# A change to a kernel

A Trainium2 kernel in raw Bass. Each change is traced through the code before it is run; then its result is given, and at the end why.

## The inputs

The reference program's inputs, by name, type and shape:

~~~text
x: float32 [3125, 256]
src: int32 [103125]
dst: int32 [103125]
edge_type_500: int32 [103125]
L0_gnn_mask_embed: float32 [256]
L0_gnn_Wl: float32 [3, 256, 256]
L0_gnn_Wr: float32 [3, 256, 256]
L0_gnn_b: float32 [3, 256]
L0_gnn_gamma: float32 [3, 256]
L0_gnn_beta: float32 [3, 256]
L0_gnn_rmean: float32 [3, 256]
L0_gnn_rvar: float32 [3, 256]
L0_ffn_gate_w: float32 [256, 16]
L0_ffn_gate_b: float32 [16]
L0_ffn_w1: float32 [16, 256, 512]
L0_ffn_b1: float32 [16, 512]
L0_ffn_w2: float32 [16, 512, 256]
L0_ffn_b2: float32 [16, 256]
L0_ffn_gamma: float32 [256]
L0_ffn_beta: float32 [256]
L1_gnn_relation_emb: float32 [500, 256]
L1_gnn_msg_w: float32 [4, 64, 64]
L1_gnn_msg_b: float32 [4, 64]
L1_gnn_upd_w: float32 [4, 64, 64]
L1_gnn_upd_b: float32 [4, 64]
L1_gnn_gate_w: float32 [1, 256]
L1_gnn_gate_b: float32 [1]
L1_ffn_Wr: float32 [256, 8]
L1_ffn_br: float32 [8]
L1_ffn_ln_g: float32 [8, 256]
L1_ffn_ln_b: float32 [8, 256]
L1_ffn_W1: float32 [8, 256, 1024]
L1_ffn_b1: float32 [8, 1024]
L1_ffn_W2: float32 [8, 1024, 256]
L1_ffn_b2: float32 [8, 256]
~~~

## The kernel

This version passes the check below. Parts that the changes do not touch are left out, as marked.

~~~python
from contextlib import ExitStack, contextmanager
import numpy as np
import concourse.bass as bass
from concourse import mybir
ALU = mybir.AluOpType
ACT = mybir.ActivationFunctionType
AX = mybir.AxisListType
F32 = mybir.dt.float32
BF16 = mybir.dt.bfloat16
I32 = mybir.dt.int32
I16 = mybir.dt.int16
F8 = mybir.dt.float8e4
U32 = mybir.dt.uint32
P = 128
N, E, D = 3125, 103125, 256
NT = -(-N // P)
TAIL = N - (NT - 1) * P
NP = NT * P
KD = D // P
J = 5
NJ = NT // J
EPS = 1e-5
EDGE_TILES = -(-E // (4 * P)) * 4
EDGE_ROWS = EDGE_TILES * P + 1024
# ... lines 25 to 28 left out
G = 2
GE = G * P
GROUPS = groups_for(NT, GE)
SW = 16
STRIPS = -(-N // SW)
SPANS = 8
DEEP = 5
LARGEST = DEEP * P
CODES = NT * SW
BATCH_S, BATCHES_S = 7, 28
WIDE = 512
assert BATCH_S * BATCHES_S == STRIPS and CODES <= 512 and GROUPS <= WIDE and STRIPS <= 256
BLOCK = 2 * P
BLOCKS = EDGE_TILES * P // BLOCK
EDGES_AT = NT - 1
PARTS, PER_PART = 101, 4
EVEN = PARTS // 16 * 16
SLOTS, BANKS, LAG, HOT = 12, 6, 2, 6
HALVES, PER_HALF = 2 * BLOCKS, 2 * PER_PART
# ... lines 48 to 53 left out
RT = -(-RELATIONS // P)
# ... lines 55 to 65 left out
        self.engine, self.sem, self.base, self.n = engine, sem, 0, 0
# ... lines 67 to 90 left out
    def sb(self, name, shape, dt=F32):
        return self.ctx.enter_context(self.nc.sbuf_tensor(name, shape, dt))
    def ps(self, name, shape, dt=F32):
        return self.ctx.enter_context(self.nc.psum_tensor(name, shape, dt))
    def sem(self, name):
        self.sems.append(self.ctx.enter_context(self.nc.semaphore(name)))
        return self.sems[-1]
# ... lines 98 to 103 left out
        self.room, self.size, self.at = room, size, 0
    def sb(self, name, shape, dt=F32):
        count = int(np.prod(shape[1:]))
        words = count if dt in (F32, I32) else -(-count // 2)
        assert self.at + words <= self.size, (name, self.at, words)
        ap = self.room[0:shape[0], self.at:self.at + words]
        self.at += words
        if dt != F32:
            ap = ap.bitcast(dt)
        ap = ap[:, 0:count]
        if len(shape) == 3:
            ap = ap.rearrange("p (a b) -> p a b", a=shape[1])
        elif len(shape) == 4:
            ap = ap.rearrange("p (a b d) -> p a b d", a=shape[1], b=shape[2])
        return ap
# ... lines 119 to 123 left out
    c.before = c.sb("before", [P, P])
# ... lines 125 to 154 left out
def prepare_edges(nc, c, I, edges, records, r_table, relation_rows, room):
    bits = SW.bit_length() - 1
# ... lines 157 to 160 left out
    with Core(nc) as k:
# ... lines 162 to 164 left out
        rel, raw, prod = k.sb("rel", [P, RT, W1]), k.sb("rel_raw", [P, RT, D]), k.sb("rel_prod", [P, RT, D])
        gw, gb, gate = k.sb("rel_gw", [P, D]), k.sb("rel_gb", [P, 1]), k.sb("rel_gate", [P, RT])
# ... lines 167 to 188 left out
        before = k.ps("edges_before", [P, 512])
        total = k.ps("edges_total", [P, 512])
        s_edges, s_link, s_rec, s_stored, s_falls, s_fell, s_flag, s_iota, s_count, s_prefix, s_pos, s_order, s_gate = (
# ... lines 192 to 194 left out
        s_clear, s_rel_in, s_gates, s_sigmoid, s_rel, s_wide, s_none, s_alive, s_x = (k.sem(f"prep_{x}") for x in (
            "clear", "rel_in", "gates", "sigmoid", "rel", "wide", "none", "alive", "x"))
        with nc.Block() as block:
            @block.sync
            def _(sp):
# ... lines 200 to 210 left out
                sp.dma_start(relation_rows[last_row:EDGE_ROWS, :].rearrange("(p k) c -> p k c", p=P), none_rows[:, :, :]).then_inc(s_stored, 16)
# ... lines 212 to 215 left out
                sp.wait_ge(s_rel, 1)
                sp.dma_start(r_table.rearrange("(t p) d -> p t d", p=P), rel[:, :, :]).then_inc(s_stored, 16)
                sp.wait_ge(s_stored, 80)
            @block.scalar
            def _(act):
                act.wait_ge(s_gates, 1)
                nc.scalar.activation(gate[:, :], gate[:, :], ACT.Sigmoid).then_inc(s_sigmoid, 1)
# ... lines 223 to 226 left out
            def _(pe):
# ... lines 228 to 231 left out
                nc.tensor.matmul(total[:, 0:STRIPS], c.ones[:, :], counts[:, 0:STRIPS], start=True, stop=True).then_inc(s_prefix, 1)
            @block.vector
            def _(dve):
# ... lines 235 to 249 left out
                v.tensor_scalar(gate[:, :], gate[:, :], gb[:, 0:1], None, ALU.add).then_inc(s_gates, 1)
# ... lines 251 to 319 left out
                v.tensor_tensor(rel[:, :, 0:D], raw[:, :, :], bc(gate[:, :].unsqueeze(2), [P, RT, D]), ALU.mult)
                v.tensor_copy(rel[:, :, D], gate[:, :]).then_inc(s_rel, 1)
            @block.gpsimd
            def _(pool):
# ... lines 324 to 330 left out
                unsorted = pool.value_load(c.flags[0:1, 0:1], min_val=0, max_val=1)
                pool.dma_start(edges[last_row:EDGE_ROWS, :].rearrange("(p k) c -> p (k c)", p=P),
                               given[last_row:EDGE_ROWS, :].rearrange("(p k) c -> p (k c)", p=P)).then_inc(s_copy, 16)
                with pool.If(unsorted):
                    pool.wait_ge(s_pos, 1)
                    with pool.Fori(0, EDGE_TILES // SCAT) as i:
                        pool.tensor_copy(slot_pos[:, :], pos_i[:, bass.ds(i * SCAT, SCAT)]).then_inc(s_gate, 1)
                        pool.tensor_copy(slot_edge[:, :, :], ed[:, bass.ds(i * SCAT, SCAT), :]).then_inc(s_gate, 1)
                        pool.wait_ge(s_gate, i * 4 + 2)
                        pool.sem_inc(s_gate, 1)
# ... lines 341 to 344 left out
                        pool.sem_inc(s_gate, 1)
# ... lines 346 to 352 left out
def edge_blocks(nc, c, loads, relation):
    bits = P.bit_length() - 1
    with Core(nc) as k:
# ... lines 356 to 358 left out
        at = k.sb("eb_at", [1, 3, EDGES_AT], I32)
# ... lines 360 to 368 left out
        src_out = k.sb("eb_src", [P, HALVES + EDGES_AT], I32)
        near_out = k.sb("eb_near", [P, HALVES + EDGES_AT])
# ... lines 371 to 374 left out
        s_lists, s_link, s_row, s_near, s_turn, s_spread, s_out, s_saved, s_more, s_pick = (k.sem(f"eb_{x}") for x in (
            "lists", "link", "row", "near", "turn", "spread", "out", "saved", "more", "pick"))
        work = RelationRows(nc, c, k, "re", *relation)
        with nc.Block() as block:
# ... lines 379 to 382 left out
            def _(act):
                work.store(act, 0, work.pairs)
                work.stored(act)
            @block.sync
            def _(sp):
                rows_of = c.lists.rearrange("a (n b e) -> a n b e", n=PARTS, b=PER_HALF)
                for parts in (slice(0, EVEN), slice(EVEN, PARTS)):
                    for a in range(2):
                        sp.dma_start(both[parts, a, :, :], rows_of[a, parts, :, :]).then_inc(s_lists, 16)
                sp.wait_ge(s_lists, 64)
# ... lines 393 to 399 stand in the diff
                sp.dma_start(c.tab["b_src_d"], src_out[:, :]).then_inc(s_saved, 16)
                sp.dma_start(c.tab["b_near_d"], near_out[:, :]).then_inc(s_saved, 16)
                sp.wait_ge(s_tables, 1)
                for name in ("g_base", "g_start", "g_tile"):
                    sp.dma_start(c.tab[name + "_d"], c.tab[name][:, :]).then_inc(s_saved, 16)
                sp.wait_ge(s_saved, 16 * 7)
                sp.wait_ge(s_more, 16 * len(loads))
            @block.vector
# ... lines 408 to 414 stand in the diff
                st.link(v.tensor_copy(row_of[:, 1, :], at[:, 2, :]))
                v.tensor_scalar(row_of[:, 1, :], row_of[:, 1, :], 0.0, float(1 << 21), ALU.is_equal, ALU.mult).then_inc(s_row, 1)
                dve.wait_ge(s_lists, 64)
                st.link(v.tensor_copy(first_i[:, 0, :], both[:, 1, :, 0]))
                st.link(v.tensor_scalar(first_i[:, 1, :], first_i[:, 0, :], bits, None, ALU.arith_shift_right))
                st.link(v.tensor_scalar_min(first_i[:, 1, :], first_i[:, 1, :], NT))
                st.link(v.tensor_copy(base[:, :], first_i[:, 1, :]))
                st.link(v.tensor_scalar_mul(base[:, :], base[:, :], float(P)))
                v.tensor_tensor(near[:, :, :], bc(base[:, :].unsqueeze(2), [PARTS, PER_HALF, P]), both[:, 1, :, :], ALU.subtract).then_inc(s_near, 1)
                dve.wait_ge(s_spread, 1)
# ... lines 425 to 432 left out
                for q in range(4):
                    out = src_out if q < 2 else near_out
                    view = out[:, 0:HALVES].rearrange("p (n b) -> p b n", b=PER_HALF)[:, (q % 2) * PER_PART:(q % 2 + 1) * PER_PART, :]
                    v.tensor_copy(view, turned[:, q, 0:BLOCKS].rearrange("p (b n) -> p b n", b=PER_PART))
                dve.wait_ge(s_turn, 2)
                v.tensor_copy(src_out[:, HALVES:], extra[:, 0:EDGES_AT])
                v.tensor_tensor(near_out[:, HALVES:], shift[:, :], extra[:, 32:32 + EDGES_AT], ALU.subtract).then_inc(s_out, 1)
# ... lines 440 to 445 left out
                st.link(v.tensor_scalar(col_i[:, 1:2], col_i[:, 0:1], size_bits, size_bits, ALU.arith_shift_right, ALU.logical_shift_left))
# ... lines 447 to 454 left out
                v.tensor_scalar_mul(c.tab["g_base"][:, :], cls[:, 0:GROUPS], float(P))
                v.tensor_scalar_mul(c.tab["g_tile"][:, 1:1 + GROUPS], cls[0:1, 0:GROUPS], 1.0)
                v.memset(c.tab["g_tile"][:, 0:1], NT)
                st.link(v.scalar_tensor_tensor(start_f[:, :], c.wide_iota[0:1, 0:GROUPS], float(GE), pos[0:1, 0:GROUPS], ALU.mult, ALU.add))
                v.tensor_scalar_min(c.tab["g_start"][:, :], start_f[:, :], float(EDGE_TILES * P)).then_inc(s_tables, 1)
            @block.tensor
            def _(pe):
# ... lines 462 to 467 left out
                for q in range(4):
                    for b in range(PER_PART):
                        half = (q % 2) * PER_PART + b
                        src = both[:, 0, half, :] if q < 2 else near[:, half, :]
# ... lines 472 to 486 left out
def group_table(v, st, per, per_i, n, size):
    st.link(v.tensor_scalar_add(per[:, 1, 0:n], per[:, 0, 0:n], float(size - 1)))
    st.link(v.tensor_copy(per_i[:, 0, 0:n], per[:, 1, 0:n]))
    bits = size.bit_length() - 1
    st.link(v.tensor_scalar(per_i[:, 1, 0:n], per_i[:, 0, 0:n], bits, bits, ALU.arith_shift_right, ALU.logical_shift_left))
    st.link(v.tensor_copy(per[:, 1, 0:n], per_i[:, 1, 0:n]))
    st.link(v.tensor_tensor(per[:, 4, 0:n], per[:, 0, 0:n], per[:, 1, 0:n], ALU.subtract))
    st.link(v.tensor_scalar_mul(per[:, 1, 0:n], per[:, 1, 0:n], 1.0 / size))
    st.link(v.memset(per[:, 2, 0:n], 0.0))
    st.link(v.tensor_tensor_scan(per[:, 3, 0:n], per[:, 1, 0:n], per[:, 2, 0:n], 0.0, ALU.add, ALU.add))
    st.link(v.tensor_tensor(per[:, 5, 0:n], per[:, 3, 0:n], per[:, 1, 0:n], ALU.subtract))
    st.link(v.tensor_scalar_mul(per[:, 5, 0:n], per[:, 5, 0:n], float(size)))
# ... lines 499 to 504 stand in the diff
        gap = k.sb(f"{name}_gap", [P, HOT, 2, P])
        onehot = k.sb(f"{name}_onehot", [P, HOT, 2, P])
# ... lines 507 to 546 stand in the diff
                    pool.wait_ge(s_sum, (n + 2))
                    pool.sem_inc(s_gate, 1)
# ... lines 549 to 562 stand in the diff
                        return half - HALVES + 1
                    return nc.s_assert_within(dve.value_load(c.tab["b_tile"][0:1, at:at + 1]), 0, NT,
                                              skip_runtime_bounds_check_because="b_tile holds node numbers over 128, clipped to NT")
                def add(n):
                    tiles = [tile_of(2 * (n - LAG) + t) for t in range(2)]
                    dve.wait_ge(s_sum, n + (SLOTS + 2 - LAG))
                    for t in range(2):
                        dve.wait_ge(s_acc, 2 * n + t + BANKS)
                        here = acc[:, bass.ds(tiles[t], 1), 0:used].rearrange("p a d -> p (a d)")
                        v.tensor_tensor(here, here, sums[:, (2 * (n - LAG) + t) % BANKS, 0:used], ALU.add).then_inc(s_acc, 1)
                v.memset(c.tab["b_tile"][:, 0:2 * LAG], NT).then_inc(s_acc, 1)
# ... lines 574 to 583 stand in the diff
                    add(n)
            @block.tensor
            def _(pe):
# ... lines 587 to 602 stand in the diff
    with Core(nc) as k:
        gate, gate_bias = k.sb(f"{name}_gate", [P, KD, ne]), k.sb(f"{name}_gate_bias", [P, ne])
        stats = k.sb(f"{name}_stats", [P, 2, J, 6])
        mean, gap, var, root, rstd, down = (k.sb(f"{name}_{x}", [P, 2, J]) for x in ("mean", "gap", "var", "root", "rstd", "down"))
        xT = k.sb(f"{name}_xT", [P, 2, KD, P])
        x_turns, scores = k.ps(f"{name}_x_turns", [P, 2, 512]), k.ps(f"{name}_scores", [P, 512])
        s_gate, s_link, s_var, s_root, s_down, s_xn, s_xt, s_xT, s_score, s_table = (k.sem(f"{name}_{x}") for x in (
            "gate_in", "link", "var", "root", "down", "xn", "xt", "xT", "score", "table"))
        if update:
            acc, weight, offset = update
            aT, tmp = k.sb(f"{name}_aT", [P, 2, KD, P]), k.sb(f"{name}_tmp", [P, J, D])
            a_turns, product = k.ps(f"{name}_a_turns", [P, 2, 512]), k.ps(f"{name}_product", [P, PRODUCTS, 512])
            s_at, s_aT, s_product, s_used = (k.sem(f"{name}_{x}") for x in ("at", "aT", "product", "used"))
        s_tables = k.sem(f"{name}_tables_in")
        with nc.Block() as block:
            @block.sync
            def _(sp):
                sp.dma_start(gate[:, :, :], gate_w.rearrange("(k p) n -> p k n", p=P), allow_slow_non_contiguous=True).then_inc(s_gate, 16)
                sp.dma_start(gate_bias[:, :], row(gate_b)).then_inc(s_gate, 16)
                for out, src in tables:
                    sp.dma_start(out, src).then_inc(s_tables, 16)
                for i in range(NJ):
                    sp.wait_ge(s_xn, (i + 1) * J)
                    sp.dma_start(xn_table[i * J * P:(i + 1) * J * P, :].rearrange("(t p) d -> p t d", p=P), c.xn[:, i * J:(i + 1) * J, :])\
# ... lines 627 to 631 left out
            def _(pe):
                def turn(t):
                    if t >= 2:
                        pe.wait_ge(s_aT, t - 1)
                    for hf in range(KD):
                        last = nc.tensor.transpose(a_turns[:, t % 2, hf * P:(hf + 1) * P], acc[:, t, hf * P:(hf + 1) * P], c.ident[:, :])
# ... lines 638 to 645 left out
                def turn_rows(t):
# ... lines 647 to 649 left out
                    for hf in range(KD):
                        last = nc.tensor.transpose(x_turns[:, t % 2, hf * P:(hf + 1) * P], c.xn[:, t, hf * P:(hf + 1) * P], c.ident[:, :])
                    last.then_inc(s_xt, 1)
                def score(t):
                    pe.wait_ge(s_xT, t + 1)
                    for hf in range(KD):
                        last = nc.tensor.matmul(scores[:, t * ne:(t + 1) * ne], xT[:, t % 2, hf, :], gate[:, hf, :], start=hf == 0, stop=hf == KD - 1)
                    last.then_inc(s_score, 1)
                pe.wait_ge(s_gate, 32)
# ... lines 659 to 670 left out
            def _(act):
                for n in range(NT + LATE + 1):
                    if update and n < NT:
# ... lines 674 to 676 left out
                        nc.scalar.activation(aT[:, n % 2, :, :].rearrange("p k c -> p (k c)"), a_turns[:, n % 2, 0:D], ACT.Copy).then_inc(s_aT, 1)
                    t = n - LATE - 1
                    if 0 <= t < NT:
# ... lines 680 to 682 left out
                        nc.scalar.activation(xT[:, t % 2, :, :].rearrange("p k c -> p (k c)"), x_turns[:, t % 2, 0:D], ACT.Copy).then_inc(s_xT, 1)
                    i, at = divmod(n - (2 * J - 2), J)
# ... lines 685 to 695 left out
            def _(dve):
# ... lines 697 to 705 left out
                for i in range(NJ):
# ... lines 707 to 724 left out
                    v.scalar_tensor_tensor(var[:, q, :], gap[:, q, :], 0.25, var[:, q, :], ALU.mult, ALU.add).then_inc(s_var, 1)
# ... lines 726 to 743 left out
        at = NT * D
# ... lines 745 to 756 left out
def gnn0_start(nc, c, I, x_dram, room, g, z, folded, relations):
    with Core(nc) as k:
# ... lines 759 to 765 left out
        s_link, s_var, s_root, s_bn, s_bnroot, s_w, s_norm, s_turn, s_hT, s_z, s_hi, s_rest, s_q1, s_q2, s_z0, s_saved = (
# ... lines 767 to 769 left out
        with nc.Block() as block:
# ... lines 771 to 814 left out
            def _(act):
# ... lines 816 to 819 left out
                def parts_of(t):
                    act.wait_ge(s_z, t + 1)
                    nc.scalar.activation(g[:, t, 2 * D:3 * D], dense0[:, t % 2, 0:D], ACT.Copy).then_inc(s_hi, 1)
                    act.wait_ge(s_rest, t + 1)
                    nc.scalar.activation(g[:, t, 0:D], rest[:, :], ACT.Copy).then_inc(s_q1, 1)
                for t in range(NT):
# ... lines 826 to 828 left out
                    nc.scalar.activation(hT[:, t % 2, :, :].rearrange("p k c -> p (k c)"), turns[:, t % 2, 0:D], ACT.Copy).then_inc(s_hT, 1)
# ... lines 830 to 853 left out
            def _(sp):
                work.store(sp, 0, 8)
                sp.wait_ge(s_norm, NT)
                sp.dma_start(z[:, D:2 * D].rearrange("(t p) d -> p t d", p=P), h[:, :, :]).then_inc(s_saved, 16)
                sp.wait_ge(s_w, 4)
                for l in (1, 2):
                    sp.dma_start(folded[l - 1, :, 0:4 * D], f.w[:, l, :, :].rearrange("p k n -> p (k n)")).then_inc(s_saved, 16)
                    sp.dma_start(folded[l - 1, :, 4 * D:5 * D], f.shift[:, l, :]).then_inc(s_saved, 16)
                for b in range(NJ):
                    work.store(sp, 8 + 2 * b, 10 + 2 * b)
                    sp.wait_ge(s_z0, (b + 1) * J)
                    sp.dma_start(z[b * J * P:(b + 1) * J * P, 0:D].rearrange("(t p) d -> p t d", p=P), f.z[:, b * J:(b + 1) * J, :])\
                        .then_inc(s_saved, 16)
                sp.wait_ge(s_saved, 16 * (5 + NJ))
# ... lines 868 to 872 left out
def matrix_and_layers(nc, c, records, m, ga, gb, x1, zh, folded, x_dram, relation):
# ... lines 874 to 876 left out
    with Core(nc) as k:
        Q, R, OWN, BANKS = 4, BATCH_S, DEEP - 2, 3
        rec = k.sb("b_rec", [P, Q, R, DEEP, 4])
        code = k.sb("b_code", [P, Q, 2, R, DEEP])
        at = k.sb("b_at", [P, 2, DEEP, P], BF16)
        gap = k.sb("b_gap", [P, 2, DEEP - OWN, P], BF16)
# ... lines 883 to 908 left out
        acc = k.ps("ly_acc", [P, 2, 512])
        turns, dense = k.ps("ly_turns", [P, 2, D]), k.ps("ly_dense", [P, 2, 512])
        s_rec = [k.sem(f"b_rec{q}") for q in range(Q)]
        s_code, s_gap, s_oh, s_at, s_strip, s_m = (k.sem(f"b_{x}") for x in ("code", "gap", "onehot", "at", "strip", "m"))
        (s_fold, s_sum, s_new, s_turn, s_hT, s_z, s_hi, s_rest, s_q1, s_q2, s_z0, s_link, s_over, s_flag, s_count, s_minus) = (
            k.sem(f"ly_{x}") for x in ("fold", "sum", "new", "turn", "hT", "z", "hi", "rest", "q1", "q2", "z0", "link",
# ... lines 915 to 920 left out
        with nc.Block() as block:
            @block.sync
            def _(sp):
                def records_in(b):
                    starts = [sp.value_load(c.tab["a_start"][0:1, b * R + n:b * R + n + 1], min_val=0, max_val=EDGE_TILES * P) for n in range(R)]
                    if b >= Q:
                        sp.wait_ge(s_oh, (b - Q + 1) * R)
# ... lines 928 to 931 left out
                def tile_in(n):
                    l, d = divmod(n, NT)
                    rows = slice(d * P, (d + 1) * P)
# ... lines 935 to 939 left out
                    if l < 2:
                        sp.dma_start(zin[:, n % 2, :], zh[l][rows, :]).then_inc(s_zin[n % 2], 16)
                    else:
                        sp.dma_start(zin[:, n % 2, 0:D], zh[l][rows, 0:D]).then_inc(s_zin[n % 2], 16)
# ... lines 944 to 978 left out
            def _(pe):
                def strip(n):
                    if n >= BANKS:
                        pe.wait_ge(s_m, n - BANKS + 1)
                    pe.wait_ge(s_at, n + 1)
                    pe.wait_ge(s_oh, n + 1)
# ... lines 985 to 1017 left out
                for n in range(steps):
# ... lines 1019 to 1027 left out
                    if q == PER - 1:
                        last.then_inc(s_sum, 1)
# ... lines 1030 to 1033 left out
                for n in range(NT, 3 * NT):
                    free(n)
                    if n - 1 < 2 * NT:
# ... lines 1037 to 1040 left out
                        add(n, range(DENSE, NT)).then_inc(s_sum, 1)
                    else:
                        add(n, range(NT)).then_inc(s_sum, 1)
# ... lines 1044 to 1046 left out
            def _(act):
                def places(n):
# ... lines 1049 to 1053 left out
                    last.then_inc(s_gap, 1)
                    if n >= 2:
                        act.wait_ge(s_strip, n - 1)
                    act.wait_ge(s_gap, n + 1)
                    nc.scalar.activation(at[:, n % 2, OWN:DEEP, :], gap[:, n % 2, :, :], ACT.Relu, bias=1.0, scale=-1.0).then_inc(s_at, 1)
                def keep(n):
                    act.wait_ge(s_strip, n + 1)
                    nc.scalar.activation(m[:, :, n * SW:(n + 1) * SW],
                                         strips[:, n % BANKS, 0:CODES].rearrange("p (t w) -> p t w", w=SW), ACT.Copy, saturate=False).then_inc(s_m, 1)
                def turned(n):
# ... lines 1064 to 1066 left out
                    nc.scalar.activation(hT[:, n % 2, :, :].rearrange("p k c -> p (k c)"), turns[:, n % 2, :], ACT.Copy).then_inc(s_hT, 1)
                def high(n):
                    act.wait_ge(s_z, n + 1)
                    nc.scalar.activation(g[1 - n // NT][:, n % NT, 2 * D:3 * D], dense[:, n % 2, 0:D], ACT.Copy).then_inc(s_hi, 1)
                def middle(n):
                    act.wait_ge(s_rest, n + 1)
                    nc.scalar.activation(g[1 - n // NT][:, n % NT, 0:D], rest[:, :], ACT.Copy).then_inc(s_q1, 1)
# ... lines 1074 to 1083 left out
                for n in range(NT - 1, 2 * NT):
# ... lines 1085 to 1088 left out
                    if d >= 0:
                        nc.scalar.activation(junk[:, :], m[:, d, :], ACT.Copy, accum_out=c.deg[:, 0, d:d + 1], saturate=False).then_inc(s_count, 1)
# ... lines 1091 to 1095 left out
            def _(dve):
                v, st = nc.vector, Steps(dve, s_link)
                def onehots(n):
# ... lines 1099 to 1114 left out
                    last.then_inc(s_oh, 1)
                def finish(n):
                    l, d = divmod(n, NT)
                    z, own, a, r = zin[:, n % 2, 0:D], zin[:, n % 2, D:2 * D], acc[:, n % 2, :], c.rdeg[:, d:d + 1]
                    dve.wait_ge(s_sum, n + 1)
# ... lines 1120 to 1180 left out
class RelationRows:
    def __init__(self, nc, c, k, name, r_table, out, first, tiles, alone=False, ring=4):
# ... lines 1183 to 1189 left out
        self.s_gate = k.sem(f"{name}_gate")
    def fetch(self, pool, first, upto):
        for q in range(first, upto):
# ... lines 1193 to 1195 left out
            pool.sem_inc(self.s_gate, 1)
# ... lines 1197 to 1205 left out
    def both(self, pool, q):
        self.fetch(pool, q, q + 1)
        if q >= 2:
            pool.sem_inc(self.s_gate, 1)
# ... lines 1210 to 1235 left out
def crowded_gnn0(nc, c, I, edges, h_tables, x1, zh0):
    with Core(nc) as k:
        h, x = k.sb("w_h", [P, NT, D]), k.sb("w_x", [P, NT, D])
        acc = k.sb("w_acc", [P, NT + 1, D + 1])
# ... lines 1240 to 1243 left out
        onehot, rows = k.sb("w_onehot", [P, G, P]), k.sb("w_rows", [P, G, D + 1])
# ... lines 1245 to 1249 left out
        sums, turns, result, counted = (k.ps(f"w_{x}", [P, 512]) for x in ("sums", "turns", "result", "counted"))
# ... lines 1251 to 1254 left out
        s_rows = c.pool_sem("w_rows")
        by_tile = "(t p) d -> p t d"
        with nc.Block() as block:
            @block.sync
            def _(sp):
                crowded = sp.value_load(c.flags[0:1, 1:2], min_val=0, max_val=1)
                with sp.If(crowded):
                    sp.dma_start(h_tables[0][0:NP, :], zh0[0:NP, D:2 * D]).then_inc(s_start, 16)
                    for name in ("g_base", "g_start", "g_tile"):
                        sp.dma_start(c.tab[name][:, :], c.tab[name + "_d"]).then_inc(s_start, 16)
# ... lines 1265 to 1268 left out
                    for layer in range(3):
# ... lines 1270 to 1283 left out
                        sp.dma_start(table[0:NP, :].rearrange(by_tile, p=P), h[:, :, :]).then_inc(s_saved, 16)
                        sp.wait_ge(s_saved, 16 * (layer + 1))
                        sp.sem_inc(s_table, 1)
                    sp.dma_start(c.x[:, :, :], x1[0:NP, :].rearrange(by_tile, p=P)).then_inc(s_saved, 16)
                    sp.wait_ge(s_saved, 64)
            @block.gpsimd
            def _(pool):
                crowded = pool.value_load(c.flags[0:1, 1:2], min_val=0, max_val=1)
                with pool.If(crowded):
                    pool.wait_ge(s_start, 112)
                    for layer in range(3):
                        if layer:
                            pool.wait_ge(s_table, layer)
                        with pool.Fori(0, GROUPS) as g:
                            pool.wait_ge(s_ed, g * 16 + layer * GROUPS * 16 + 16)
                            pool.sem_inc(s_one, 1)
                            for t in range(G):
                                pool.indirect_dma_start(rows[:, t, 0:D], None, h_tables[min(layer, 1)],
                                                        bass.IndirectOffsetOnAxis(ap=ed[:, t, 0:1], axis=0)).then_inc(s_rows, 16)
            @block.vector
            def _(dve):
                v, st = nc.vector, Steps(dve, s_link)
                crowded = dve.value_load(c.flags[0:1, 1:2], min_val=0, max_val=1)
                with dve.If(crowded):
# ... lines 1308 to 1312 left out
                    with dve.Fori(0, EDGE_TILES) as e:
                        dve.wait_ge(s_used, e + 1)
                        v.tensor_scalar(low[:, :], c.iota[:, 0:P], part[:, 0, bass.ds(e, 1)], None, ALU.is_equal)
                        v.tensor_scalar(tile_of[:, :], c.iota[:, 0:NT], part[:, 1, bass.ds(e, 1)], None, ALU.is_equal).then_inc(s_cnt, 1)
# ... lines 1317 to 1319 left out
                    for layer in range(3):
                        st.link(v.memset(acc[:, :, :], 0.0))
                        with dve.Fori(0, GROUPS) as g, st.each(g, GROUPS, 2):
# ... lines 1323 to 1330 left out
                            here = acc[:, bass.ds(tile, 1), :].rearrange("p a d -> p (a d)")
# ... lines 1332 to 1361 left out
            def _(pe):
                crowded = pe.value_load(c.flags[0:1, 1:2], min_val=0, max_val=1)
                with pe.If(crowded):
# ... lines 1365 to 1369 left out
                    for layer in range(3):
                        with pe.Fori(0, GROUPS) as g:
# ... lines 1372 to 1375 left out
                            last.then_inc(s_sum, 1)
# ... lines 1377 to 1396 left out
def experts(nc, c, I, name, ne, nf, tiles, softmax_first, w1, b1, w2, b2, logits, xn_table, norm, act_fn, combine_rows, relation=None, out=None):
    ys = c.dram(f"{name}_ys", [NP + P if out is not None else tiles * P, D])
    with Core(nc) as k:
        weight = k.sb(f"{name}_weight", [P, 2, NT])
        slot = k.sb(f"{name}_slot", [P, 2, NT], I32)
# ... lines 1402 to 1404 left out
def feed_forward(nc, c, name, ne, nf, tiles, softmax_first, logits, w1, b1, w2, b2, norm, act_fn, relation, weight, slot, xn_table, ys, out):
    FC, Q, Y = nf // P, 4, 4 if out is not None else 2
# ... lines 1407 to 1410 left out
    with Core(nc) as k:
# ... lines 1412 to 1443 left out
        rank, total, named_at = pY[0], pY[1], pX[0]
# ... lines 1445 to 1469 left out
        with nc.Block() as block:
# ... lines 1471 to 1479 left out
            def _(sp):
                def first(t, s):
# ... lines 1482 to 1484 left out
                    half = KD * nf // 2
# ... lines 1486 to 1492 left out
                def stored(i, s):
                    sp.wait_ge(s_yb, 2 * i + s + 1)
                    sp.dma_start(ys[bass.ds((i - 1) * (2 * P) + s * P, P), :], yb[:, s, :]).then_inc(s_st[s], 16)
# ... lines 1496 to 1526 left out
                else:
                    for s in range(Y):
                        sp.wait_ge(s_added[s], 16 * (tiles // Y))
                    for n in range(J):
                        rows = slice(n * N // J, (n + 1) * N // J)
                        sp.dma_start(out[rows, :], ys[rows, :]).then_inc(s_copied, 16)
                    sp.wait_ge(s_copied, 16 * J)
            @block.tensor
            def _(pe):
# ... lines 1536 to 1569 left out
                nc.tensor.matmul(total[:, 0:NT * ne], c.ones[:, :], flat, start=True, stop=True).then_inc(s_rank, 1)
# ... lines 1571 to 1597 left out
            def _(act):
# ... lines 1599 to 1601 left out
                for q in range(2):
                    act.wait_ge(s_tiles, q + 1)
                    nc.scalar.activation(named[:, q, :, 1, :], tile_hit[:, q, :, :], ACT.Copy, scale=c.lane[:, 0:1]).then_inc(s_named, 1)
# ... lines 1605 to 1609 left out
                with act.Fori(0, tiles // 2) as i:
                    for s in range(2):
# ... lines 1612 to 1622 left out
                        for f in range(FC):
                            if f % BF == 0:
                                act.wait_ge(s_h, t * HB + f // BF + 1 + 2 * HB)
                            nc.scalar.activation(hT[:, s, f, :], pH[s][:, f * P:(f + 1) * P], act_fn,
                                                 bias=b1s[:, bass.ds(e, 1), f]).then_inc(s_hT, 1)
# ... lines 1628 to 1781 left out
class RowNorm:
    def __init__(self, nc, k, name):
        self.nc = nc
        self.stats, self.mean, self.gap, self.var, self.root, self.rstd = (k.sb(f"{name}_{x}", [P, J] + more) for x, more in (
            ("stats", [6]), ("mean", []), ("gap", []), ("var", []), ("root", []), ("rstd", [])))
# ... lines 1787 to 1790 left out
    def rows(self, dve, v, st, src, dst, n):
# ... lines 1792 to 1800 left out
        v.scalar_tensor_tensor(self.var[:, :], self.gap[:, :], 0.25, self.var[:, :], ALU.mult, ALU.add).then_inc(self.s_var, 1)
# ... lines 1802 to 1806 left out
def gather_results(nc, c, name, k, ys, slot):
# ... lines 1808 to 1810 left out
    def work(pool):
        pool.memset(k.got[:, :, NT - 1, :], 0.0).then_inc(k.s_rest, 1)
        for i in range(NJ):
            if i == NJ - 1:
                pool.wait_ge(k.s_rest, 1)
            for t in range(i * J, i * J + J):
                n = P if t < NT - 1 else TAIL
                for q in range(2):
                    pool.indirect_dma_start(k.got[0:n, q, t, :], None, ys,
                                            bass.IndirectOffsetOnAxis(ap=slot[0:n, q, t:t + 1], axis=0)).then_inc(k.s_got[i], 16)
    return work
def combine_and_norm(nc, c, name, I, ys, weight, slot, xn, h_table):
    with Core(nc) as k:
# ... lines 1824 to 1828 left out
        mean, gap, var, root, rstd, down, rstd_src, down_src = (k.sb(f"{name}_{x}", [P, 2, J]) for x in (
# ... lines 1830 to 1833 left out
        s_saved = [k.sem(f"{name}_saved{q}") for q in range(2)]
        y = k.got[:, 0, :, :]
        with nc.Block() as block:
# ... lines 1837 to 1840 left out
            def _(sp):
                sp.dma_start(g[:, :], row(I["L0_ffn_gamma"])).then_inc(s_gb, 16)
                sp.dma_start(b[:, :], row(I["L0_ffn_beta"])).then_inc(s_gb, 16)
                for i in range(NJ):
                    sp.wait_ge(s_last, i + 1)
                    sp.wait_ge(s_row, (i + 1) * J)
                    sp.dma_start(h_table[i * J * P:(i + 1) * J * P, :].rearrange("(t p) d -> p t d", p=P), out[:, i % 2, :, :])\
                        .then_inc(s_saved[i % 2], 16)
                for q in range(2):
                    sp.wait_ge(s_saved[q], 16 * ((NJ + 1 - q) // 2))
            @block.scalar
            def _(act):
# ... lines 1853 to 1863 left out
                def next_rows(i):
                    act.wait_ge(s_down2, i + 1)
                    if i >= 2:
                        act.wait_ge(s_saved[i % 2], 16 * (i // 2))
# ... lines 1868 to 1886 left out
            def _(dve):
# ... lines 1888 to 1900 left out
                def sum_up(i):
                    dve.wait_ge(k.s_got[i], 16 * 2 * J)
                    for q in range(2):
                        for j in range(J):
                            t = i * J + j
                            to = xn[:, t, :] if q == 0 else y[:, t, :]
                            last = v.scalar_tensor_tensor(y[:, t, :], k.got[:, q, t, :], weight[:, q, t:t + 1], to, ALU.mult, ALU.add)
                        st.link(last)
                    moments(y, 0, i).then_inc(s_var1, 1)
# ... lines 1910 to 1921 left out
                def scale_next(i):
# ... lines 1923 to 1930 left out
                    if i >= 2:
                        dve.wait_ge(s_saved[i % 2], 16 * (i // 2))
# ... lines 1933 to 1979 left out
class Beside:
# ... lines 1981 to 1991 left out
        t, at = divmod(n - self.FIRST - late, self.EVERY)
# ... lines 1993 to 2030 left out
    def scalar(self, act, n):
        nc = self.nc
        if n == self.TABLES + 4:
            act.wait_ge(self.s_turn, 1)
            nc.scalar.activation(self.wT[:, :, :].rearrange("p m d -> p (m d)"), self.turns[:, :], ACT.Copy).then_inc(self.s_turned, 1)
        if n == self.TABLES + 12:
            act.wait_ge(self.s_turn, 2)
            nc.scalar.activation(self.hT[:, :, :].rearrange("p m c -> p (m c)"), self.turns[:, 0:D], ACT.Copy).then_inc(self.s_turned, 1)
        if (t := self.tile(n, 4)) is not None:
            act.wait_ge(self.s_turn, t + 3)
            act.wait_ge(self.s_result, t + 2)
            nc.scalar.activation(self.hT[:, :, :].rearrange("p m c -> p (m c)"), self.turns[:, 0:D], ACT.Copy).then_inc(self.s_turned, 1)
# ... lines 2043 to 2055 left out
def gnn1(nc, c, I, relation_rows, h_table, logits, xn_table):
    with Core(nc) as k:
        acc = k.sb("acc1", [P, NT + 1, D + 1])
        weight, offset = k.sb("g1_weight", [P, KD, D]), k.sb("g1_offset", [P, D])
        with Core(nc) as kk:
# ... lines 2061 to 2064 left out
            beside = Beside(nc, c, kk, wm, bm, wu, bu, weight, offset)
            aggregate(nc, c, "agg_r", h_table, W1, acc, relation_rows, kernels, beside)
        norm_and_gate(nc, c, "ng1", E1, I["L1_ffn_Wr"], I["L1_ffn_br"], logits, xn_table, (acc, weight, offset))
def build(nc, I, out):
    with Core(nc) as c:
# ... lines 2070 to 2075 left out
        relation_rows = c.dram("relation_rows", [EDGE_ROWS, W1])
# ... lines 2077 to 2083 left out
        c.tab = {}
        c.lists = c.dram("edge_lists", [2, EDGE_TILES * P])
        block_tables = {"b_src": ([P, HALVES + EDGES_AT], I32), "b_near": ([P, HALVES + EDGES_AT], F32),
                        "b_tile": ([1, HALVES], I32), "b_start": ([1, EDGES_AT], I32)}
        for name, (shape, dt) in block_tables.items():
            c.tab[name + "_d"] = c.dram(name + "_d", shape, dt)
        for name, (shape, dt) in tables.items():
            c.tab[name + "_d"] = c.dram(name + "_d", shape, dt)
        shared = c.sb("parts1_and_x", [P, NT * GW // 2])
        c.x = shared[:, 0:NT * D].rearrange("p (t d) -> p t d", d=D)
        gb = shared[:, :].bitcast(BF16).rearrange("p (t w) -> p t w", t=NT)
        x1, h_tables, zh0 = gnn0(nc, c, I, edges, r_table, relation_rows, gb, tables)
        free = NT * D
        for name in ("g_base", "g_start", "g_tile", "b_src", "b_near", "b_start"):
            (parts, size), dt = {**tables, **block_tables}[name]
            c.tab[name] = shared[0:parts, free:free + size].bitcast(dt)
# ... lines 2100 to 2106 stand in the diff
                      [(c.tab[n][:, :], c.tab[n + "_d"]) for n in ("b_src", "b_near", "b_start")]
                      + [(c.tab["b_tile"][:, 2 * LAG:HALVES + 2 * LAG], c.tab["b_tile_d"])])
        c.h = c.sb("h1", [P, NT, D])
        h1_table = c.dram("h1_table", [NP, W1])
        def finish0(ys, weight, slot, xn):
            combine_and_norm(nc, c, "f0", I, ys, weight, slot, xn, h1_table)
        experts(nc, c, I, "f0", E0, F0, TILES0, False, I["L0_ffn_w1"], I["L0_ffn_b1"], I["L0_ffn_w2"], I["L0_ffn_b2"],
                logits[0], xn_table, None, ACT.Relu, finish0,
                (r_table, relation_rows, sum(SHARES[:3]), SHARES[3]))
        gnn1(nc, c, I, relation_rows, h1_table, logits[1], xn_table)
        experts(nc, c, I, "f1", E1, F1, TILES1, True, I["L1_ffn_W1"], I["L1_ffn_b1"], I["L1_ffn_W2"], I["L1_ffn_b2"],
# ... lines 2118 to 2150 left out
~~~

## The check

Each version is built for the chip and then run in the instruction-level simulator with its race detector on. The run must end, and the outputs must be finite and agree with the reference within bounds. A version can fail by a data race, a semaphore race, a deadlock, NaN or inf, wrong values, a read of memory that it has not written, or a refusal by the build. The simulator fills memory that was never written with NaN and refuses most reads of bytes that still belong to an earlier tile.

## Change 1, to the kernel above

~~~diff
--- before.py
+++ after.py
@@ -393,7 +393,7 @@
                 for out, src in loads:
                     sp.dma_start(out, src, allow_slow_non_contiguous=True).then_inc(s_more, 16)
                 sp.wait_ge(s_row, 1)
-                sp.dma_start(c.tab["b_start_d"], at[:, 0, :]).then_inc(s_saved, 16)
+                sp.dma_start(c.tab["b_start_d"], at[:, 1, :]).then_inc(s_saved, 16)
                 sp.wait_ge(s_near, 1)
                 sp.dma_start(c.tab["b_tile_d"].rearrange("a (n b) -> (a n) b", n=PARTS), first_i[:, 1, :]).then_inc(s_saved, 16)
                 sp.wait_ge(s_out, 1)
@@ -408,7 +408,6 @@
             def _(dve):
                 v, st = nc.vector, Steps(dve, s_link)
                 starts = c.tab["a_start"][0:1, P // SW:P // SW * EDGES_AT + 1:P // SW]
-                v.tensor_scalar(at[:, 0, :], starts, bits, bits, ALU.arith_shift_right, ALU.logical_shift_left)
                 v.tensor_scalar(at[:, 1, :], starts, bits, None, ALU.arith_shift_right)
                 st.link(v.tensor_scalar(at[:, 2, :], starts, P - 1, None, ALU.bitwise_and))
                 v.tensor_copy(row_of[:, 0, :], at[:, 1, :])
@@ -499,6 +498,7 @@
 def aggregate(nc, c, name, table, width, acc, relation_rows, kernels, beside):
     used = D + 1
     total = BLOCKS + EDGES_AT // 2
+    saved = c.saved[:, :].rearrange("p (t d) -> p t d", d=used)
     with Core(nc) as k:
         rows = k.sb(f"{name}_rows", [P, SLOTS, 2, width])
         rel = k.sb(f"{name}_rel", [P, SLOTS, 2, width])
@@ -507,40 +507,47 @@
         sums = k.ps(f"{name}_sums", [P, BANKS, 512])
         s_rel = [k.sem(f"{name}_rel{s}") for s in range(SLOTS)]
         s_rows = [c.pool_sem(f"{name}_rows{s}") for s in range(SLOTS)]
-        s_gap, s_oh, s_ready, s_sum, s_acc, s_gate = (k.sem(f"{name}_{x}") for x in (
-            "gap", "onehot", "ready", "sum", "acc", "gate"))
+        s_gap, s_oh, s_ready, s_save, s_sum, s_acc, s_gate = (k.sem(f"{name}_{x}") for x in (
+            "gap", "onehot", "ready", "save", "sum", "acc", "gate"))
         with nc.Block() as block:
             @block.scalar
             def _(act):
                 for kernel in kernels:
                     kernel.load(act)
+                def keep(half):
+                    at = half + 2 * LAG
+                    tile = act.value_load(c.tab["b_tile"][0:1, at:at + 1], min_val=0, max_val=NT)
+                    n, t = divmod(half, 2)
+                    act.wait_ge(s_ready, n + 1)
+                    if half:
+                        act.wait_ge(s_save, half)
+                    nc.scalar.activation(saved[:, bass.ds(tile, 1), :].rearrange("p a d -> p (a d)"), rows[:, n % SLOTS, t, 0:used], ACT.Copy)\
+                        .then_inc(s_save, 1)
                 def places(n):
-                    g = n
+                    g, older = n, n - (HOT - 1)
                     act.wait_ge(s_sum, g + (SLOTS + 2 - HOT))
                     for t in range(2):
                         last = nc.scalar.activation(gap[:, n % HOT, t, :], c.iota[:, 0:P], ACT.Abs, bias=c.tab["b_near"][:, bass.ds(g * 2 + t, 1)])
                     last.then_inc(s_gap, 1)
+                    if 0 <= older < BLOCKS:
+                        keep(2 * older)
                     act.wait_ge(s_gap, g + 1)
                     nc.scalar.activation(onehot[:, n % HOT, :, :], gap[:, n % HOT, :, :], ACT.Relu, bias=1.0, scale=-1.0).then_inc(s_oh, 1)
+                    if 0 <= older < BLOCKS:
+                        keep(2 * older + 1)
                 for n in range(total):
                     if n == SLOTS:
                         for kernel in kernels:
                             kernel.order_blades(act)
                         beside.ordered(act)
                     places(n)
-                    beside.scalar(act, n)
+                    beside.scalar(act, n - (HOT - 1))
             @block.sync
             def _(sp):
                 for n in range(BLOCKS):
                     sp.wait_ge(s_sum, n + 2)
                     src = relation_rows[n * BLOCK:(n + 1) * BLOCK, :].rearrange("(k p) c -> p k c", p=P)
                     sp.dma_start(rel[:, n % SLOTS, :, :], src).then_inc(s_rel[n % SLOTS], 16)
-                for n in range(BLOCKS, total):
-                    starts = [sp.value_load(c.tab["b_start"][0:1, at:at + 1], min_val=0, max_val=EDGE_TILES * P)
-                              for at in (2 * (n - BLOCKS), 2 * (n - BLOCKS) + 1)]
-                    sp.wait_ge(s_sum, n + 2)
-                    for t in range(2):
-                        sp.dma_start(rel[:, n % SLOTS, t, :], relation_rows[bass.ds(starts[t], P), :]).then_inc(s_rel[n % SLOTS], 16)
             @block.gpsimd
             def _(pool):
                 def gather(n, indices):
@@ -549,14 +556,11 @@
                     for t in range(2):
                         pool.indirect_dma_start(rows[:, n % SLOTS, t, :], None, table,
                                                 bass.IndirectOffsetOnAxis(ap=indices[:, t:t + 1], axis=0)).then_inc(s_rows[n % SLOTS], 16)
-                for n in range(total):
+                for n in range(BLOCKS):
                     gather(n, c.tab["b_src"][:, n * 2:n * 2 + 2])
             @block.vector
             def _(dve):
                 v = nc.vector
-                def loads_of(n):
-                    slot = [q for q in range(n + 1) if q % SLOTS == n % SLOTS]
-                    return sum(16 if q < BLOCKS else 32 for q in slot)
                 def tile_of(half):
                     at = half + 2 * LAG
                     if half >= HALVES:
@@ -574,10 +578,11 @@
                 v.memset(acc[:, :, :], 0.0).then_inc(s_acc, BANKS - 1)
                 dve.wait_ge(s_acc, BANKS)
                 for n in range(total):
-                    dve.wait_ge(s_rel[n % SLOTS], loads_of(n))
-                    dve.wait_ge(s_rows[n % SLOTS], (n // SLOTS + 1) * 32)
-                    here = rows[:, n % SLOTS, :, 0:used]
-                    v.tensor_tensor(here, here, rel[:, n % SLOTS, :, 0:used], ALU.mult).then_inc(s_ready, 1)
+                    if n < BLOCKS:
+                        dve.wait_ge(s_rel[n % SLOTS], (n // SLOTS + 1) * 16)
+                        dve.wait_ge(s_rows[n % SLOTS], (n // SLOTS + 1) * 32)
+                        here = rows[:, n % SLOTS, :, 0:used]
+                        v.tensor_tensor(here, here, rel[:, n % SLOTS, :, 0:used], ALU.mult).then_inc(s_ready, 1)
                     add(n)
                     beside.vector(dve, v, n)
                 for n in range(total, total + LAG):
@@ -587,16 +592,21 @@
                 for q in range(2 * LAG):
                     last = nc.tensor.matmul(sums[:, BANKS - 1 - q, 0:used], c.zero_b[:, 0:P], c.zero_b[:, 0:used], start=True, stop=True)
                 last.then_inc(s_sum, SLOTS + 1)
-                def sum_up(g, n):
-                    pe.wait_ge(s_acc, 2 * (g + LAG + 1))
-                    pe.wait_ge(s_oh, g + 1)
-                    pe.wait_ge(s_ready, g + 1)
+                def again(n, t):
+                    at = 2 * (n - BLOCKS) + t
+                    half = pe.value_load(c.tab["b_start"][0:1, at:at + 1], min_val=0, max_val=HALVES - 1)
+                    tile = pe.value_load(c.tab["b_tile"][0:1, bass.ds(half + 2 * LAG, 1)], min_val=0, max_val=NT)
+                    return saved[:, bass.ds(tile, 1), :].rearrange("p a d -> p (a d)")
+                def sum_up(n):
+                    terms = [rows[:, n % SLOTS, t, 0:used] if n < BLOCKS else again(n, t) for t in range(2)]
+                    pe.wait_ge(s_acc, 2 * (n + LAG + 1))
+                    pe.wait_ge(s_oh, n + 1)
+                    pe.wait_ge(s_save, min(2 * n + 2, HALVES))
                     for t in range(2):
-                        last = nc.tensor.matmul(sums[:, (2 * n + t) % BANKS, 0:used], onehot[:, n % HOT, t, :], rows[:, n % SLOTS, t, 0:used],
-                                                start=True, stop=True)
+                        last = nc.tensor.matmul(sums[:, (2 * n + t) % BANKS, 0:used], onehot[:, n % HOT, t, :], terms[t], start=True, stop=True)
                     last.then_inc(s_sum, 1)
                 for n in range(total):
-                    sum_up(n, n)
+                    sum_up(n)
                     beside.tensor(pe, n)
 def norm_and_gate(nc, c, name, ne, gate_w, gate_b, logits, xn_table, update=None, tables=()):
     PRODUCTS, LATE = 3, 2 * J
@@ -2100,7 +2110,8 @@
             free += size
         c.tab["b_tile"] = c.sb("b_tile", [1, HALVES + 2 * LAG], I32)
         crowded_gnn0(nc, c, I, edges, h_tables, x1, zh0)
-        c.xn = c.sb("xn", [P, NT, D])
+        c.saved = c.sb("xn", [P, (NT + 1) * (D + 1)])
+        c.xn = c.saved[:, 0:NT * D].rearrange("p (t d) -> p t d", d=D)
         logits = [c.sb(f"logits{q}", [P, NT, ne]) for q, ne in enumerate((E0, E1))]
         xn_table = c.dram("xn_table", [NP, D])
         norm_and_gate(nc, c, "ng0", E0, I["L0_ffn_gate_w"], I["L0_ffn_gate_b"], logits[0], xn_table, None,
~~~

### Trace

**Step 1. Hunks in order.**
1. SP in `edge_blocks`: `b_start_d` is stored from `at[:, 1, :]` instead of `at[:, 0, :]`.
2. DVE in `edge_blocks`: the write of `at[:, 0, :]` is removed.
3. `aggregate`: new view `saved` of `c.saved`, 26 tiles by 257 words.
4. New semaphore `s_save`. ACT gains `keep`, two per trip, five trips late; `beside.scalar` is shifted by five. SP loses the loads for n >= BLOCKS.
5. Pool gathers only BLOCKS blocks; `loads_of` goes.
6. DVE multiplies only for n < BLOCKS, with a new expression for the `s_rel` thresholds.
7. PE: `again` reads `b_start` and `b_tile` and takes `saved`; the wait on `s_ready` becomes one on `s_save`.
8. `build`: `c.saved` replaces the `xn` tensor; `c.xn` becomes a view of it.

**Step 2. Constants.** NT = 25 and EDGE_TILES = 202 * 4 = 808. BLOCKS = 404, HALVES = 808, EDGES_AT = 24, total = 416. SLOTS is 12, HOT 6, BANKS 6 and LAG 2.

**Step 3. Is `at[:, 1, :]` ready when SP stores it?** DVE writes `at[:, 1, :]`, then the linked `at[:, 2, :]`, then two further linked or signalled operations, the last with `.then_inc(s_row, 1)`. SP does `sp.wait_ge(s_row, 1)` first. The Trainium skill calls the VectorE queue strict FIFO, and the link makes DVE wait between these writes and the increment. The value is now start >> 7, a half number. No printed line reads `at[:, 0, :]` any more; lines 360 to 368, 371 to 374 and 472 to 486 are not printed.

**Step 4. Does `saved` hold the right half?** `keep(half)` writes `saved[b_tile[half]]`, so several halves with one first tile overwrite each other. Is the survivor the wanted one? Take boundary tile T+1 starting at edge 1000: half 7, offset 104. Half 7 begins with a node in tile T or below, and half 8 begins at T+1 or above, since edges are in destination order. Half 7 is therefore the last with its first tile, and it survives. If the offset is 0, the half begins in T+1 itself; a later half may overwrite that slot. Then `row_of[:, 1, :]` is set to 1 << 21 by `ALU.is_equal, ALU.mult`; that term appears meant to push the column out of range, as the earlier version also needed to avoid counting twice. The surviving finite row is then multiplied by zero. Its use lies in unprinted lines, but that protection is unaltered.

**Step 5. Bounds and written bytes.** Tiles are clipped to NT = 25 by `tensor_scalar_min`, and `saved` has 26 slots. PE reads only slot `b_tile[half]`, written by `keep(half)`. Edge 103125 lies in half 805, under the limit 807. Index `half + 2 * LAG` is at most 811 of 812. The loads come from the `ng0` table list, which fills `b_tile[4:812]`; DVE's memset writes 0 to 3 only, so it does not meet these reads.

**Step 6. ACT first trips.** s_sum begins at 13. `places(n)` waits s_sum >= n + 8. Trips 0 to 5 pass with that first signal. At n = 5, older = 0: `keep(0)` waits s_ready >= 1 and `keep(1)` also waits s_save >= 1. At n = 6 the wait is 14, so `sum_up(0)` must be done. `sum_up(0)` needs s_oh >= 1 and s_save >= 2, both from trips up to 5. The chain closes with no cycle.

**Step 7. Middle trip.** Trip 200 needs s_sum >= 208, meaning sum_ups 0 to 194. It keeps block 195 and wants s_ready 196. `sum_up(195)` wants s_save 392, given by that trip, and s_acc 2 * 198 = 396. DVE starts at 6 and adds 2 per trip, so 396 is reached by adds 0 to 194. `add(194)` needs s_sum >= 206, sum_ups 0 to 192. DVE's product 195 comes after `add(194)`. No operation waits for a later one.

**Step 8. Last trips.** Block 403 is kept at n = 408, which needs s_sum 416, that is sum_ups 0 to 402. `sum_up(403)` and all later ones want min(2n + 2, 808) = 808. Trip 415 has older 410 and skips keep. Every half is kept, and no read of `saved` begins before s_save reaches 808. Both writer and reader are closed by that wait.

**Step 9. The removed `s_ready` wait on PE.** Is `rows` ordered for PE? `keep(2n)` waits s_ready >= n + 1 and s_save 2n + 2 follows it, so the wait on s_save carries the DVE product to PE. The re-gather of a slot waits s_sum >= n + 2, thus sum_up(n - 12), which itself required both keeps of that block. Writes to one `saved` slot are ordered by `act.wait_ge(s_save, half)`, so every threshold has one meaning.

**Step 10. Removed loads.** SP issues one DMA per block, so `(n // SLOTS + 1) * 16` is exact: block 12 in slot 0 gives 32. Gathers give 32 each. After BLOCKS, DVE touches neither buffer, and PE does not read `rows`. One semaphore per slot has at most one outstanding block, because the next waits on s_sum.

**Step 11. `onehot` reuse.** Slot n % 6 is rewritten after s_sum >= n + 8, so `sum_up(n - 6)` is finished. `gap` is read before `s_gap` advances through `act.wait_ge(s_gap, g + 1)` and the order of ACT's queue; the overwrite six trips later also follows s_oh through PE.

**Step 12. Shift of `beside.scalar`.** `scalar(m)` now runs in trip m + 5, which needs `sum_up(m - 1)` and product m. Could PE or DVE block? `tensor(m)` follows `sum_up(m)`, and `vector(m)` follows product m and `add(m)`. `add(m)` needs sum_up(m - 2), so waits on scalar work numbered m or less have no cycle. Calls with numbers 411 to 415 no longer occur, and numbers -5 to -1 do. `FIRST`, `EVERY`, `TABLES` and the range test in `tile` are left out, so neither end can be closed; `0 <= t` is not visible either. This remains a residual risk.

**Step 13. `c.saved` and the life of xn.** The layer-0 `xn` is last used, in printed lines, by `combine_and_norm` under `finish0`, before `gnn1`. `ng1` takes `(acc, weight, offset)` and stores its own `c.xn` rows. Whether it first reads old `c.xn` lies in lines left out; `c.h` exists as the separate layer-1 tensor. Views of `c.xn` are 25 * 256 = 6400 words of 6682, used by index as before.

**Step 14. Legality and space.** Operands of `keep` and `again` are F32 in SBUF, 257 wide, all 128 partitions; the output is 1028 bytes, under one 2 KiB bank. PE already uses `value_load` elsewhere. ACT writes SBUF legally. Growth is 282 words, 1128 bytes per partition; the full total cannot be formed.

**Step 15. Weighing.** No printed line gives a race, a missing write or a wait cycle. The riskiest access is PE's read of `saved` through two loaded numbers, closed by `pe.wait_ge(s_save, min(2 * n + 2, HALVES))` and by the order of destinations. The unseen end range of `Beside`, the space total and the life of `xn` keep some doubt. The forecast is that the version passes.

Verdict before the run: it passes the check (chance of passing: 82 in 100).

### Result

The version passed the check. It also gave the right result on a Trainium2 chip.

## Why change 1 passed

A near version failed with a data race:

~~~text
RaceCondition: Single-core race (core 0)
WRITE(xn) without proper synchronization with prior op WRITE(xn) which is Activation instruction #1649, but this WRITE is only synchronized with Activation instructions through #1647.
Prior Instruction I-26016 : ACT Activation out=[dt.float32@xn_set:R[Activation_tmp_26014][[6682, 128], [1, 257]]] in=[dt.float32@agg_r_rows_set:[[6240, 128], [1, 257]], 0, 1, 0] func=ActivationFunctionType.Copy 
Current Instruction I-26023 : ACT Activation out=[dt.float32@xn_set:R[Activation_tmp_26021][[6682, 128], [1, 257]]] in=[dt.float32@agg_r_rows_set+260:[[6240, 128], [1, 257]], 0, 1, 0] func=ActivationFunctionType.Copy  update:S[agg_r_save]++1
~~~

From that version to this one (the hunks that bear on the fault; one other is left out):

~~~diff
--- before.py
+++ after.py
@@ -516,18 +515,25 @@
                 for kernel in kernels:
                     kernel.load(act)
+                def keep(half):
+                    at = half + 2 * LAG
+                    tile = act.value_load(c.tab["b_tile"][0:1, at:at + 1], min_val=0, max_val=NT)
+                    n, t = divmod(half, 2)
+                    act.wait_ge(s_ready, n + 1)
+                    if half:
+                        act.wait_ge(s_save, half)
+                    nc.scalar.activation(saved[:, bass.ds(tile, 1), :].rearrange("p a d -> p (a d)"), rows[:, n % SLOTS, t, 0:used], ACT.Copy)\
+                        .then_inc(s_save, 1)
                 def places(n):
-                    g = n
+                    g, older = n, n - (HOT - 1)
                     act.wait_ge(s_sum, g + (SLOTS + 2 - HOT))
                     for t in range(2):
                         last = nc.scalar.activation(gap[:, n % HOT, t, :], c.iota[:, 0:P], ACT.Abs, bias=c.tab["b_near"][:, bass.ds(g * 2 + t, 1)])
                     last.then_inc(s_gap, 1)
+                    if 0 <= older < BLOCKS:
+                        keep(2 * older)
                     act.wait_ge(s_gap, g + 1)
                     nc.scalar.activation(onehot[:, n % HOT, :, :], gap[:, n % HOT, :, :], ACT.Relu, bias=1.0, scale=-1.0).then_inc(s_oh, 1)
-                def save(n):
-                    tiles = [act.value_load(c.tab["b_tile"][0:1, 2 * (n + LAG) + t:2 * (n + LAG) + t + 1], min_val=0, max_val=NT) for t in range(2)]
-                    act.wait_ge(s_ready, n + 1)
-                    for t in range(2):
-                        last = nc.scalar.activation(saved[:, bass.ds(tiles[t], 1), :].rearrange("p a d -> p (a d)"), rows[:, n % SLOTS, t, 0:used], ACT.Copy)
-                    last.then_inc(s_save, 1)
+                    if 0 <= older < BLOCKS:
+                        keep(2 * older + 1)
                 for n in range(total):
                     if n == SLOTS:
@@ -535,8 +541,6 @@
                             kernel.order_blades(act)
                         beside.ordered(act)
-                    if 0 <= n - behind < BLOCKS:
-                        save(n - behind)
                     places(n)
-                    beside.scalar(act, n)
+                    beside.scalar(act, n - (HOT - 1))
             @block.sync
             def _(sp):
@@ -598,5 +602,5 @@
                     pe.wait_ge(s_acc, 2 * (n + LAG + 1))
                     pe.wait_ge(s_oh, n + 1)
-                    pe.wait_ge(s_save, min(n + 1, BLOCKS))
+                    pe.wait_ge(s_save, min(2 * n + 2, HALVES))
                     for t in range(2):
                         last = nc.tensor.matmul(sums[:, (2 * n + t) % BANKS, 0:used], onehot[:, n % HOT, t, :], terms[t], start=True, stop=True)
~~~

The fragile place is the pair of ACT copies per block, each writing `saved[:, bass.ds(tile, 1), :]` at a loaded tile number. Consecutive halves often share a first tile, and the slot must end with the last of them, since `again` reads that half's row.

In the near version both copies of `save(n)` ran with no wait between them, and only `last` carried `.then_inc(s_save, 1)`. The message names this pair: I-26016 reads `agg_r_rows_set`, I-26023 reads it at `+260` (t = 0 and t = 1), and only the second updates `agg_r_save`. The prior write is instruction #1649, but ACT was synchronized only through #1647.

Here every copy increments `s_save`, and `keep(half)` first runs `act.wait_ge(s_save, half)`, so copy `half` starts after all earlier copies have completed. PE's count follows: `min(2 * n + 2, HALVES)`, ending at 808.

The deciding rule comes from the message: two ACT writes that may meet need a completion wait or an explicit drain between them. The Trainium skill calls ScalarE's queue strict FIFO; whether the near version goes wrong on a chip was not run.

The trace in hindsight. The forecast was right. Step 9 decided it: "Writes to one `saved` slot are ordered by `act.wait_ge(s_save, half)`" is the line whose absence the near run punishes. Step 15 ranked PE's read as the riskiest access, while the near run broke at ACT's two writes.

One sentence of step 11 is the wrong way round: `gap` is read after `s_gap` advances, because the Relu that reads it stands behind `act.wait_ge(s_gap, g + 1)`. The step's conclusion about reuse still holds.

The pass settles the doubts of steps 12 to 14 for this build and data: the shifted `Beside` calls, the layer-0 life of `xn`, and the space total. Step 4's offset-0 case and step 12 rested on lines left out.

To carry over. When a change adds several ACT writes to slots chosen at run time, check that a completion wait or an explicit drain stands between each write and the next, and that the consumer's threshold covers every one.
